# A change to a kernel

A Trainium2 kernel in raw Bass. Each change is traced through the code before it is run; then its result is given, and at the end why.

## The inputs

From the reference program:

~~~python
kernel_name = 'mk_adaln_attn_ffn_d1_seqx_r8_5a3939'
~~~

The reference program's inputs, by name, type and shape:

~~~text
x: float32 [32, 32, 512]
itok_B_0_30: int32 [32]
itok_B_0_7: int32 [32]
L0_cond_weights: float32 [32, 32, 32]
L0_attn_wq: float32 [512, 512]
L0_attn_wk: float32 [512, 512]
L0_attn_wv: float32 [512, 512]
L0_attn_wo: float32 [512, 512]
L0_cond2_W: float32 [512, 512]
L0_cond2_Wr: float32 [8, 512]
L0_cond2_A: float32 [8, 16, 512]
L0_cond2_B: float32 [8, 512, 16]
L0_ffn_up: float32 [16, 32, 128]
L0_ffn_down: float32 [16, 128, 32]
L0_ffn_perm: int32 [512]
~~~

## The kernel

This version passes the check below. Parts that the changes do not touch are left out, as marked.

~~~python
from contextlib import ExitStack
import numpy as np
import concourse.bass as bass
from concourse import mybir
F32 = mybir.dt.float32
F32R = mybir.dt.float32r
I32 = mybir.dt.int32
U32 = mybir.dt.uint32
BF16 = mybir.dt.bfloat16
ALU = mybir.AluOpType
ACT = mybir.ActivationFunctionType
AX_X = mybir.AxisListType.X
P = 128
B, T, D = 32, 32, 512
NH, HD = 32, 16
E, R = 8, 16
FH, FD, FM = 16, 32, 128
LANG_BIAS, SCALING = 5.0, 2.0
KC = D // P
TILES = B * T // P
BT = P // T
GT = 2
G = TILES // GT
# ... lines 24 to 30 stand in the diff
_W = 0
for _name, _n in [("ident", P), ("cos", T), ("sin", T), ("causal", T), ("head", HG), ("seq", BT),
                  ("pos", 1), ("expert", E), ("expert16", E)]:
# ... lines 34 to 36 left out
def constants():
# ... lines 38 to 47 left out
    put("sin", np.where((p % HD < HD // 2)[:, None], -np.sin(by_row), np.sin(by_row)))
    put("causal", np.where(np.arange(T)[None] <= (p % T)[:, None], 0.0, MASKED))
    put("head", (p // HD % HG)[:, None] == np.arange(HG)[None])
    put("seq", (p // T)[:, None] == np.arange(BT)[None])
    put("pos", (p % T)[:, None])
# ... lines 53 to 59 stand in the diff
            return ctx.enter_context(nc.sbuf_tensor(name, shape, dt))
        def sem(name):
            return ctx.enter_context(nc.semaphore(name))
        WT = {n: sb(f"{n}T", [P, 2, KC, D], F32R) for n in ("wq", "wk", "wv", "wo", "w2")}
        aT = sb("aT", [P, 2, KC, P], F32R)
# ... lines 65 to 71 stand in the diff
        xs = sb("xs", [P, XS, GT, D])
        wg = sb("wg", [P, TILES, T])
        wbd = sb("wbd", [P, GT, BT, T])
        xc = sb("xc", [P, 2, KC, N], F32R)
        qr = sb("qr", [P, KC, N])
        kr = sb("kr", [P, KC, N])
        rot = sb("rot", [P, 2, N])
        kbd = sb("kbd", [P, GT, KC, BT, HG * T])
        vz = sb("vz", [P, GT, NH // 2, 3 * HD])
# ... lines 81 to 92 stand in the diff
        act0, act1 = (act[:, r, :, :, :].rearrange("p a b n -> p (a b n)") for r in range(2))
        pbd0 = pbd[:, 0, :, :, :].rearrange("p b c d -> p (b c d)")
        raw = {"wq": rows_of(pbd0), "wk": rows_of(act0), "wv": rows_of(act1), "wo": rows_of(act0)}
# ... lines 96 to 109 stand in the diff
            return 4 * g + i if g else min(i + 1, 3)
        def pT(i):
            return pr[:, (i - 1) % 5, :, :]
        act_flat = act[:, 0, :, :, :].rearrange("p a b n -> p (a b n)")
        lg = act_flat[0:E, 0:N]
# ... lines 115 to 118 left out
        def cut(*shape):
            n = int(np.prod(shape))
            v = small[:, _s[0]:_s[0] + n]
            _s[0] += n
            return v if len(shape) == 1 else v.rearrange("p (a b) -> p a b", a=shape[0])
        mx, sm = cut(4, NH // 2), cut(4, NH // 2)
        langf = cut(TILES)
        bias = cut(TILES, E)
        unused = cut(G)
# ... lines 128 to 134 stand in the diff
        ident = con("ident")
        BANKS = {"A": 2, "S": 2, "F": 4}
        rings = {r: [ctx.enter_context(nc.psum_tensor(f"ps_{r}{i}", [P, 512], F32)) for i in range(n)]
                 for r, n in BANKS.items()}
        full = {r: [sem(f"{r}{i}_full") for i in range(n)] for r, n in BANKS.items()}
        free = {r: [sem(f"{r}{i}_free") for i in range(n)] for r, n in BANKS.items()}
        def A(g, k):
            return "A", 8 * g + k
        def S_scores(g, i):
            return "S", 4 * g + 2 * max(0, g - 1) + i
        def S_down(g, h):
            return "S", 4 * min(g + 2, G) + 2 * g + h
        F_AT = {}
        def f_fill(*names):
            for name in names:
# ... lines 150 to 166 stand in the diff
            return A(G, t) if g == G - 1 else Fi(g, "PV", t)
        def prep(name, k=0):
            return Fi(name, k)
# ... lines 170 to 177 left out
        COND, Q, K_, V = 0, 2, 4, 6
        def bank(item):
            r, n = item
            return rings[r][n % BANKS[r]]
        def wait_free(eng, item):
            r, n = item
            if n >= BANKS[r]:
                eng.wait_ge(free[r][n % BANKS[r]], n // BANKS[r])
        def wait_full(eng, item):
            r, n = item
            eng.wait_ge(full[r][n % BANKS[r]], n // BANKS[r] + 1)
        def wait_read(eng, item):
            r, n = item
            eng.wait_ge(free[r][n % BANKS[r]], n // BANKS[r] + 1)
# ... lines 192 to 203 left out
        def wait_pv(eng, n):
            tile, c = n // 4, n % 4
            if c == 3:
                wait_full(eng, PVi(tile // GT, tile % GT))
            else:
                eng.wait_ge(pv_done, 3 * tile + c + 1)
        def s_full(item):
            return full[item[0]][item[1] % BANKS[item[0]]]
        def s_free(item):
            return free[item[0]][item[1] % BANKS[item[0]]]
        d_x = [sem(f"d_x{g}") for g in range(G)]
# ... lines 215 to 221 stand in the diff
        idx_ready = sem("idx_ready")
        setup = sem("setup")
# ... lines 224 to 230 stand in the diff
        kbd_v, kbd_p, scored = sem("kbd_v"), sem("kbd_p"), sem("scored")
        maxed, exped = sem("maxed"), sem("exped")
        mask_ready = sem("mask_ready")
# ... lines 234 to 252 stand in the diff
            wq_rows = wq.rearrange("(c p) k -> p c k", p=P)
            sp.dma_start(raw["wq"][:, 0:2, :], wq_rows[:, 0:2, :]).then_inc(d_w["wq"], 16)
            load_x(0)
            sp.dma_start(raw["wq"][:, 2:4, :], wq_rows[:, 2:4, :]).then_inc(d_wq2, 16)
            sp.wait_ge(d_wg, 16 * GT)
            load_w("wk")
            load_w("wv")
            sp.wait_ge(d_seq, 16)
            sp.dma_start(rows, seq_rows).then_inc(d_rows, 16)
            load_x(1)
            sp.wait_ge(d_rows, 16)
            sp.dma_start(wg[:, GT:TILES, :],
                         rows.rearrange("(t b) (c d) -> (b c) t d", b=BT, c=T)[:, GT:TILES, :]).then_inc(d_wgs, 16)
            wait_w(sp, "wk")
            load_w("wo")
# ... lines 268 to 291 stand in the diff
            pool.memset(pbd[:, 1, :, :, :], 0.0).then_inc(pbd_zero, 1)
            def cond_rows(t):
                pool.indirect_dma_start(out=wg[:, t, :], out_offset=None,
                                        in_=wcond.rearrange("s c d -> (s c) d"),
                                        in_offset=bass.IndirectOffsetOnAxis(ap=idx[:, t:t + 1], axis=0)
                                        ).then_inc(d_wg, 16)
            def cond_seqs():
                pool.indirect_dma_start(out=seq_rows, out_offset=None,
                                        in_=wcond.rearrange("s c d -> s (c d)"),
                                        in_offset=bass.IndirectOffsetOnAxis(
                                            ap=ids[0:B, 2, 0:1].bitcast(U32), axis=0)
                                        ).then_inc(d_seq, 16)
            def perm_rows():
                for c in range(KC):
                    pool.indirect_dma_start(out=raw_w2b[c], out_offset=None, in_=w2b,
                                            in_offset=bass.IndirectOffsetOnAxis(
                                                ap=permc[:, c:c + 1].bitcast(U32), axis=0)
                                            ).then_inc(d_w["w2b"], 16)
            def rope(g, i):
# ... lines 311 to 313 left out
                pool.tensor_tensor(rv, rv, con("sin").unsqueeze(1).to_broadcast([P, 2 * N // T, T]),
                                   ALU.mult).then_inc(rot_sin, 1)
                pool.wait_ge(rot_sin, ropes_to(g, i))
                wait_read(pool, A(g, (Q, K_)[i // 2] + i % 2))
                pool.tensor_tensor(dst, dst, rv, ALU.add).then_inc(roped, 1)
            def k_blocks(g, t, c):
# ... lines 320 to 326 left out
                pool.tensor_tensor(
# ... lines 328 to 330 left out
                    ALU.mult).then_inc(kbd_p, 1)
            def wo_los():
                for h in range(2):
                    rows = slice(2 * h, 2 * h + 2)
# ... lines 335 to 340 stand in the diff
                pool.tensor_tensor(pr[:, i, :, :], pr[:, i, :, :],
                                   mx[:, i, :].unsqueeze(2).to_broadcast([P, NH // 2, T]),
                                   ALU.mult).then_inc(normed, 1)
# ... lines 344 to 349 left out
            pool.wait_ge(d_w["wk"], 16)
# ... lines 351 to 356 left out
            wait_w(pool, "wq")
            pool.memset(pbd[:, 0, :, :, :], 0.0).then_inc(pbd_zero, 1)
            for g in range(G):
# ... lines 360 to 367 left out
                if g + 1 < G:
                    for i in range(1, 4):
                        rope(g + 1, i)
# ... lines 371 to 376 stand in the diff
                pe.matmul(dst, hi_l, hi_r, start=start, stop=False, skip_group_check=skip)
                pe.matmul(dst, hi_l, lo_r, start=False, stop=False, skip_group_check=skip)
                return pe.matmul(dst, lo_l, hi_r, start=False, stop=stop, skip_group_check=skip)
            def prep_w2(k):
                it = prep("w2", k)
                wait_free(pe, it)
                for c in range(KC):
                    last = pe.transpose(bank(it)[:, P * c:P * c + P], raw_w2b[c][:, P * k:P * k + P], ident)
                last.then_inc(s_full(it), 1)
            def prep_b():
                it = prep("b")
                wait_free(pe, it)
                for c in range(KC):
                    last = pe.transpose(bank(it)[:, P * c:P * c + P], raw_w2b[c][:, D:WB], ident)
                last.then_inc(s_full(it), 1)
            def cond(g, t):
# ... lines 393 to 396 left out
                for c in range(KC):
                    last = pe.matmul(bank(it)[:, P * c:P * c + P], xs[:, g % XS, t, P * c:P * c + P],
                                     wbd[:, t, :, :], start=True, stop=True)
                last.then_inc(s_full(it), 1)
            def qk(g, name, first, i):
                W = WT[name]
                if name == "wq" and i == 0:
                    for t in range(GT):
                        wait_read(pe, A(g, COND + t))
                it = A(g, first + i)
                wait_free(pe, it)
                for h in range(2):
                    c = 2 * i + h
                    for k in range(KC):
                        if g == 0 and c == 0 and k % 2 == 0:
                            wait_w(pe, name, k // 2 + 1)
                        last = mm3(bank(it)[:, N * h:N * h + N],
# ... lines 414 to 416 left out
            def v(g, t):
                it = A(g, V + t)
                wait_free(pe, it)
                W = WT["wv"]
                for k in range(KC):
                    last = mm3(bank(it)[:, :], xc[:, 0, k, P * t:P * t + P], xc[:, 1, k, P * t:P * t + P],
                               W[:, 0, k, :], W[:, 1, k, :], k == 0, k == KC - 1)
                last.then_inc(s_full(it), 1)
            def scores(g, t):
# ... lines 426 to 433 left out
                for c in range(KC):
                    wait_kbd(pe, g, t, c)
                    for b in range(BT):
                        at = P * t + T * b
                        for r in range(2):
                            rows = slice(P // 2 * r, P // 2 * r + P // 2)
                            last = pe.matmul(bank(its[r])[T * b:T * b + T, P * c:P * c + P],
                                             qr[rows, c, at:at + T], kbd[rows, t, c, b, :], start=False, stop=True,
                                             skip_group_check=True)
                            if c == KC - 1 and b == BT - 1:
                                last.then_inc(s_full(its[r]), 1)
                    if c < KC - 1:
                        last.then_inc(scored, 1)
            def pv(g, t, c):
                it = PVi(g, t)
                if c == 0:
                    wait_free(pe, it)
                    wait_read(pe, A(g, V + t))
                n = 8 * g + 4 * t + c
                pe.wait_ge(pbd_a, n // 2 + 1)
                for e in range(2):
                    for j in range(4):
                        last = pe.matmul(bank(it)[32 * j:32 * j + 32, P * c:P * c + P],
                                         vz[:, t, 4 * c + j, HD * e:HD * e + 2 * HD],
# ... lines 458 to 494 stand in the diff
                wait_read(pe, Fi(g, "LR"))
                for t in range(GT):
                    last = pe.transpose(bank(it)[:, E * t:E * t + E], lg[:, P * t:P * t + P], ident[0:E, 0:E])
                last.then_inc(s_full(it), 1)
            def turn_gates(g):
# ... lines 500 to 502 left out
                for t in range(GT):
                    last = pe.transpose(bank(it)[:, P * t:P * t + P],
                                        gex[:, t, :, :].rearrange("p e r -> p (e r)"), ident)
                last.then_inc(s_full(it), 1)
            def experts_base(g, c):
# ... lines 508 to 510 left out
                W, h = WT["w2"], c % 2
# ... lines 512 to 514 left out
            def experts_lora(g, i):
                it = Fi(g, "W", i)
                pe.wait_ge(hg_ready, g + 1)
                for h in range(2):
                    c = 2 * i + h
                    last = mm3(bank(it)[:, N * h:N * h + N], bT[:, 0, P * c:P * c + P], bT[:, 1, P * c:P * c + P],
                               hg[:, 0, :], hg[:, 1, :], False, h == 1, skip=True)
                last.then_inc(s_full(it), 1)
            def ffn_up(g, r):
                wait_read(pe, Fi(g, "W", r))
                for c in (2 * r, 2 * r + 1):
                    for j in range(4):
# ... lines 527 to 529 left out
                        at = slice(FD * j, FD * j + FD)
                        last = pe.matmul(bank(it)[:, N * (c % 2):N * (c % 2) + N], upw[at, c, :], x2[at, c, :],
                                         start=True, stop=True)
                        if c % 2:
                            last.then_inc(s_full(it), 1)
            def ffn_down(g, c):
                it = S_down(g, c // 2)
                if c % 2 == 0:
                    wait_free(pe, it)
                    for j in range(4):
                        wait_read(pe, Fi(g, "UP", c // 2, j))
                for j in range(4):
                    last = pe.matmul(bank(it)[32 * j:32 * j + 32, N * (c % 2):N * (c % 2) + N],
                                     dn[:, 4 * c + j, :], act[:, c // 2, j, c % 2, :],
# ... lines 544 to 562 stand in the diff
            pe.wait_ge(d_cst, 16)
            keep_busy(20)
            cond(0, 0)
# ... lines 566 to 571 left out
            pe.wait_ge(d_w["w2b"], 16 * KC)
# ... lines 573 to 575 left out
            wait_w(pe, "wv")
# ... lines 577 to 582 left out
            for g in range(G):
                more = g + 1 < G
                if g:
# ... lines 586 to 592 stand in the diff
                    turn_logits(g - 1)
                scores(g, 1)
                if g:
# ... lines 596 to 606 left out
                if g == 0:
# ... lines 608 to 619 left out
                    wait_w(pe, "wo")
                elif more:
# ... lines 622 to 628 left out
                    for c in range(KC):
                        pv(g, 0, c)
                    ffn_down(g - 1, 2)
                    ffn_down(g - 1, 3)
# ... lines 633 to 640 stand in the diff
                    pv(g, 0, 1)
                    ffn_up(g - 1, 1)
                    ffn_down(g - 1, 0)
# ... lines 644 to 671 stand in the diff
            for c in range(1, KC):
                experts_base(G - 1, c)
            turn_gates(G - 1)
            experts_lora(G - 1, 0)
            experts_lora(G - 1, 1)
            ffn_up(G - 1, 0)
# ... lines 678 to 686 stand in the diff
                return sc.activation(dst, src, ACT.Copy)
            def w_his(name, src, dst, landed):
                for h, got in enumerate(landed):
                    if got is not None:
                        sc.wait_ge(got, 16)
                    rows = slice(KC // len(landed) * h, KC // len(landed) * h + KC // len(landed))
                    copy(dst[:, 0, rows, :], src[:, rows, :]).then_inc(w_hi, 1)
            def blocks(g):
                sc.wait_ge(d_wgs, 16)
                wait_full(sc, A(g - 1, COND + 1))
# ... lines 697 to 700 left out
            def turned_hi(it, dst):
                wait_full(sc, it)
                copy(dst, bank(it)[:, :]).then_inc(prep_hi, 1)
            def cond_hi(g, t):
                it = A(g, COND + t)
                wait_full(sc, it)
                copy(xc[:, 0, :, P * t:P * t + P], bank(it)[:, :].rearrange("p (c n) -> p c n", c=KC)
                     ).then_inc(xc_hi, 1)
            def v_out(g, t):
                it = A(g, V + t)
                if g == 0 and t == 0:
                    sc.wait_ge(vz_zero, 1)
                if g:
                    wait_full(sc, PVi(g - 1, t))
                wait_full(sc, it)
                dst = vz[:, t, :, :].rearrange("p q (s f) -> p q s f", f=HD)[:, :, 0:3:2, :]
                copy(dst, bank(it)[:, :].rearrange("p (q s f) -> p q s f", s=2, f=HD)).then_inc(s_free(it), 1)
# ... lines 718 to 726 left out
            def h_out(g):
                it = Fi(g, "LH")
                wait_full(sc, it)
                copy(hs, bank(it)[:, 0:N]).then_inc(s_free(it), 1)
            def probs_block(g, t, i):
                n = 4 * g + 2 * t + i
                sc.wait_ge(turned, n + 1)
                if n >= 2:
                    wait_pv(sc, 2 * (n - 2) + 1)
                else:
                    sc.wait_ge(pbd_zero, 2)
                for b in range(BT):
                    at = slice(T * b, T * b + T)
                    last = copy(pbd[at, i, :, b, :], pT(2 * t + i)[at, :, :])
                last.then_inc(pbd_a, 1)
            def split_hi(it, dst, s):
                wait_full(sc, it)
                copy(dst, bank(it)[:, :].rearrange("p (c n) -> p c n", n=dst.shape[-1])).then_inc(s, 1)
            def gelu(g, r):
                for j in range(4):
                    it = Fi(g, "UP", r, j)
                    wait_full(sc, it)
                    if g and j == 0:
                        wait_full(sc, S_down(g - 1, r))
                    sc.activation(act[:, r, j, :, :], bank(it)[:, :].rearrange("p (h n) -> p h n", h=2), ACT.Gelu
                                  ).then_inc(s_free(it), 1)
            def x2_out(g):
                for i in range(2):
                    it = Fi(g, "W", i)
                    wait_full(sc, it)
# ... lines 757 to 767 stand in the diff
            cond_hi(0, 0)
            cond_hi(0, 1)
            w_his("wk", raw["wk"], WT["wk"], (d_w["wk"], None))
            w_his("wv", raw["wv"], WT["wv"], (d_w["wv"], None))
# ... lines 772 to 783 left out
            w_his("a", raw_a, aT, (d_w["a"],))
            w_his("r", raw_r, rT, (d_w["r"],))
            for g in range(G):
                more = g + 1 < G
                if g:
# ... lines 789 to 795 stand in the diff
                    exp(g, 1)
                    gate_exp(g - 1)
                else:
                    probs_block(0, 0, 0)
                    probs_block(0, 0, 1)
# ... lines 801 to 805 left out
                if g:
                    probs_block(g, 0, 0)
                    gelu(g - 1, 0)
# ... lines 809 to 832 stand in the diff
            x2_out(G - 1)
            gelu(G - 1, 0)
            gelu(G - 1, 1)
            y_out(G - 1, 0)
            y_out(G - 1, 1)
        @block.vector
        def _(ve):
            steps = [0]
            def step(ins):
                steps[0] += 1
                ins.then_inc(setup, 1)
                ve.wait_ge(setup, steps[0])
            def split_lo(it, hi, lo, s_hi, n_hi):
                ve.wait_ge(s_hi, n_hi)
                src = bank(it)[:, 0:hi.free_size()]
                if len(hi.shape) == 3:
                    src = src.rearrange("p (c n) -> p c n", n=hi.shape[-1])
                wait_full(ve, it)
                ve.tensor_tensor(lo, src, hi.bitcast(F32), ALU.subtract).then_inc(s_free(it), 1)
            def w_los(name, src, dst, n, halves=(0, 1)):
                for h in halves[:n]:
                    rows = slice(KC // n * h, KC // n * h + KC // n)
                    ve.wait_ge(w_hi, W_AT[name] + h + 1)
                    ve.tensor_tensor(dst[:, 1, rows, :], src[:, rows, :], dst[:, 0, rows, :].bitcast(F32),
                                     ALU.subtract).then_inc(w_lo, 1)
            def w2_los(*ks):
# ... lines 859 to 869 stand in the diff
            def blocks(g):
                ve.wait_ge(*((d_wgs, 16) if g else (d_wg, 16 * GT)))
                if g:
                    wait_full(ve, A(g - 1, COND + 1))
# ... lines 874 to 877 left out
            def rope(g, i):
# ... lines 879 to 887 left out
                half = HD // 2
# ... lines 889 to 891 left out
                ve.tensor_tensor(dst, src.rearrange("p (c d) -> p c d", d=T),
                                 con("cos").unsqueeze(1).to_broadcast([P, 2 * N // T, T]), ALU.mult
                                 ).then_inc(s_free(it), 1)
                if (g, i) == (0, 3):
                    rv = rot_of(g, i).rearrange("p c (b d) -> p (c b) d", d=T)
                    ve.wait_ge(rot_v, 1)
                    ve.tensor_tensor(rv, rv, con("sin").unsqueeze(1).to_broadcast([P, 2 * N // T, T]),
                                     ALU.mult).then_inc(rot_v, 1)
# ... lines 900 to 902 left out
            def k_blocks(g, t, c):
# ... lines 904 to 910 left out
                ve.tensor_tensor(
# ... lines 912 to 914 left out
                    ALU.mult).then_inc(kbd_v, 1)
            def max_shift(g, i):
# ... lines 917 to 922 left out
                ve.tensor_tensor(pr[:, i, :, :], src, mx[:, i, :].unsqueeze(2).to_broadcast([P, NH // 2, T]),
                                 ALU.subtract).then_inc(s_free(it), 1)
            def sums(g, i):
                n = 4 * g + i
                ve.wait_ge(exped, n + 1)
                ve.tensor_reduce(sm[:, i, :], pr[:, i, :, :], AX_X, ALU.add).then_inc(summed, 1)
# ... lines 929 to 934 left out
                ve.transpose(pT(i), pr[:, i, :, :]).then_inc(turned, 1)
            def o_lo(g, t):
# ... lines 937 to 950 stand in the diff
                ve.tensor_copy(lg, bank(it)[0:E, 0:N]).then_inc(s_free(it), 1)
            gsteps = [0]
# ... lines 953 to 956 left out
            def gates_top(g):
# ... lines 958 to 963 left out
                ve.tensor_tensor(L, bank(it)[:, 0:GT * E].rearrange("p (t e) -> p t e", t=GT),
                                 bias[:, GT * g:GT * g + GT, :], ALU.add).then_inc(s_free(it), 1)
# ... lines 966 to 976 left out
                ve.tensor_tensor(e2, m2, m1, ALU.subtract).then_inc(gap, 1)
            def gates_out(g):
# ... lines 979 to 987 left out
                ve.tensor_scalar(gex, cand.unsqueeze(3).to_broadcast([P, GT, E, R]), SCALING, None,
                                 ALU.mult).then_inc(gex_ready, 1)
            def gate_h(g):
                it = Fi(g, "GTR")
                wait_full(ve, it)
                wait_read(ve, Fi(g, "LH"))
                ve.tensor_tensor(hgf, bank(it)[:, 0:N], hs, ALU.mult).then_inc(s_free(it), 1)
                wait_read(ve, it)
# ... lines 996 to 1009 stand in the diff
            step(ve.tensor_copy(langf, ids[:, 1, :]))
            step(ve.tensor_tensor(bias, con("expert").unsqueeze(1).to_broadcast([P, TILES, E]),
                                  langf.unsqueeze(2).to_broadcast([P, TILES, E]), ALU.is_equal))
            step(ve.tensor_scalar(bias, bias, LANG_BIAS, None, ALU.mult))
# ... lines 1014 to 1020 stand in the diff
            cond_lo(0, 0)
            cond_lo(0, 1)
            w_los("wk", raw["wk"], WT["wk"], 2)
# ... lines 1024 to 1043 left out
            for g in range(G):
                more = g + 1 < G
                if g:
# ... lines 1047 to 1053 stand in the diff
                    logits_out(g - 1)
                    gates_top(g - 1)
                    max_shift(g, 2)
# ... lines 1057 to 1081 left out
                if g == 0:
# ... lines 1083 to 1091 left out
                    w_los("a", raw_a, aT, 1)
                    w_los("r", raw_r, rT, 1)
                else:
                    if g + 2 < G:
# ... lines 1096 to 1140 stand in the diff
    of_seq = np.broadcast_to(a["itok_B_0_30"][np.arange(P) % B][:, None], (P, TILES))
    a["ids"] = np.stack([a["itok_B_0_30"][seq_at], a["itok_B_0_7"][seq_at], of_seq], axis=1)
    for n in ("L0_attn_wq", "L0_attn_wk"):
# ... lines 1144 to 1152 left out
def kernel(**inputs):
# ... lines 1154 to 1157 left out
    arrays, args = {}, []
    def give(name, a):
        a = np.ascontiguousarray(a)
        arrays[name] = a
        args.append(nc.dram_tensor(name, a.shape, mybir.dt.from_np(a.dtype), kind="ExternalInput").ap())
    given = laid_out(inputs)
# ... lines 1164 to 1172 stand in the diff
~~~

## The check

Each version is built for the chip and then run in the instruction-level simulator with its race detector on. The run must end, and the outputs must be finite and agree with the reference within bounds. A version can fail by a data race, a semaphore race, a deadlock, NaN or inf, wrong values, a read of memory that it has not written, or a refusal by the build. The simulator fills memory that was never written with NaN and refuses most reads of bytes that still belong to an earlier tile. The race detector takes semaphore waits and drains, with what follows from them, as order. Queue order serves between TensorE's matmuls and transposes, except in the row-tile case below; on another engine it does not order a compute instruction's write after an earlier compute instruction's read, whatever the distance. It also counts as data races, when nothing orders them, two engines on one PSUM bank and 32-partition quadrant, reads included; two matmuls from different row tiles of one tiling mode into one bank and quadrant; and two Pool instructions in which different Q7 cores both read or both write the same 16 partitions, the cores being counted from each operand's start partition. A wait on an engine's compute instruction covers its earlier compute instructions. Most reads of SBUF or PSUM bytes last written under another tensor's name are refused, padding included.

## Change 1, to the kernel above

~~~diff
--- before.py
+++ after.py
@@ -24,7 +24,7 @@
 N = GT * P
 HC = P // HD
 HG = HC // 2
-XS = 3
+XS = 2
 MASKED = -1.0e30
 NEVER = -3.0e38
 _AT = {}
@@ -53,7 +53,7 @@
     put("expert", np.arange(E)[None])
     put("expert16", np.arange(E)[None] + 16)
     return c
-def build(nc, x, who, wcond, wq, wk, wv, wo, w2b, wr, wa, up, down, perm, consts, cols, rows, out):
+def build(nc, x, xT, who, wcond, wq, wk, wv, wo, w2b, wr, wa, up, down, perm, consts, rows, out):
     ctx = ExitStack()
     with ctx:
         def sb(name, shape, dt=F32):
@@ -65,7 +65,6 @@
         rT = sb("rT", [P, 2, KC, E], F32R)
         bT = sb("bT", [P, 2, D], F32R)
         dn = sb("dn", [P, FH, FD])
-        unperm = sb("unperm", [P, KC, D], F32R)
         cst = sb("cst", [P, CW])
         mask_b = sb("mask_b", [P, T], BF16)
         ident_b = sb("ident_b", [P, P], BF16)
@@ -81,12 +80,15 @@
         pr = sb("pr", [P, 5, NH // 2, T])
         pbd = sb("pbd", [P, 2, NH // 2, BT, T])
         x1 = sb("x1", [P, 2, KC, N], F32R)
-        y2 = sb("y2", [P, 2, KC, N], F32R)
+        xt = sb("xt", [P, 2, KC, N])
+        hg = sb("hg", [P, 2, N], F32R)
+        y = sb("y", [P, KC, N])
         x2 = sb("x2", [P, KC, N])
         act = sb("act", [P, 2, 4, 2, N])
         small = sb("small", [P, 348])
         idx = sb("idx", [P, TILES], U32)
         permc = sb("permc", [P, KC], I32)
+        row_at = sb("row_at", [P, G, KC], U32)
         upw = sb("upw", [P, KC, FM])
         def rows_of(tile):
             return tile.rearrange("p (c k) -> p c k", c=KC)
@@ -96,14 +98,12 @@
         rot_odd = x2[:, 2:4, :]
         kbd1 = kbd[:, 1, :, :, :].rearrange("p c b k -> p (c b k)")
         WB = D + P
-        raw_w2b = [xs[:, 2, :, :].rearrange("p c d -> p (c d)")[:, 0:WB]] + [kbd1[:, WB * c:WB * c + WB]
+        raw_w2b = [xt[:, 1, :, :].rearrange("p c n -> p (c n)")[:, 0:WB]] + [kbd1[:, WB * c:WB * c + WB]
                                                                             for c in range(KC - 1)]
         raw_a = rows_of(x2[:, 0:2, :].rearrange("p a n -> p (a n)"))
         seq_rows = kr[0:B, :, :].rearrange("p c n -> p (c n)")
-        col_no = act1[:, 0:D]
-        raw_r = rows_of(act1[:, D:D + KC * E])
-        attn = x1
-        hg = y2[:, :, 0, :]
+        raw_r = rows_of(act1[:, 0:KC * E])
+        attn = xc
         def rot_of(g, i):
             return rot_odd if g == 0 and i % 2 else rot[:, :, :]
         def ropes_to(g, i):
@@ -128,7 +128,6 @@
         L, eq, cand, oh1, oh2 = (cut(GT, E) for _ in range(5))
         L2 = cut(GT, E)
         m1, m2, i1, e2, g1, g2 = (cut(GT) for _ in range(6))
-        permf = cut(KC)
         ids = sb("ids", [P, 3, TILES], I32)
         def con(name):
             return cst[:, _AT[name][0]:_AT[name][1]]
@@ -150,17 +149,15 @@
                 F_AT[name] = len(F_AT)
         f_fill(("w2", 0), ("w2", 1), ("w2", 2), ("b", 0), ("w2", 3))
         def f_ffn(g):
-            f_fill((g, "XT", 1), (g, "LR"), (g, "LH"), (g, "W", 0), (g, "LT"), (g, "W", 1), (g, "GTR"))
+            f_fill((g, "LR"), (g, "LH"), (g, "W", 0), (g, "LT"), (g, "W", 1), (g, "GTR"))
             f_fill(*((g, "UP", r, j) for r in range(2) for j in range(4)))
-        f_fill((0, "PV", 0), (0, "PV", 1), (0, "WO", 0), (0, "WO", 1), (0, "XT", 0))
+        f_fill((0, "PV", 0), (0, "PV", 1), (0, "WO", 0), (0, "WO", 1))
         for _g in range(1, G - 1):
             f_ffn(_g - 1)
-            f_fill((_g, "PV", 0), (_g, "PV", 1), (_g - 1, "UN", 0), (_g - 1, "UN", 1), (_g, "WO", 0),
-                   (_g, "WO", 1), (_g, "XT", 0))
+            f_fill((_g, "PV", 0), (_g, "PV", 1), (_g, "WO", 0), (_g, "WO", 1))
         f_ffn(G - 2)
-        f_fill((G - 1, "WO", 0), (G - 2, "UN", 0), (G - 1, "XT", 0), (G - 2, "UN", 1), (G - 1, "WO", 1))
+        f_fill((G - 1, "WO", 0), (G - 1, "WO", 1))
         f_ffn(G - 1)
-        f_fill((G - 1, "UN", 0), (G - 1, "UN", 1))
         def Fi(*name):
             return "F", F_AT[name]
         def PVi(g, t):
@@ -215,7 +212,9 @@
         d_cst, d_ids, d_permc = sem("d_cst"), sem("d_ids"), sem("d_permc")
         d_w = {n: sem(f"d_{n}") for n in ("wq", "wk", "wv", "wo", "w2b", "a", "r")}
         d_seq, d_rows = sem("d_seq"), sem("d_rows")
-        d_wq2, d_cols = sem("d_wq2"), sem("d_cols")
+        d_wq2 = sem("d_wq2")
+        d_xt = [sem(f"d_xt{g}") for g in range(G)]
+        d_x1 = [sem(f"d_x1_{g}") for g in range(G)]
         d_up, d_dn, d_wg, d_wgs = sem("d_up"), sem("d_dn"), sem("d_wg"), sem("d_wgs")
         w_hi, w_lo, wo_lo = sem("w_hi"), sem("w_lo"), sem("wo_lo")
         d_out = [sem(f"d_out{g}") for g in range(G)]
@@ -224,7 +223,7 @@
         wbd_ready = sem("wbd_ready")
         vz_zero = sem("vz_zero")
         prep_hi = sem("prep_hi")
-        unperm_ready = sem("unperm_ready")
+        rows_ready = sem("rows_ready")
         xc_hi = sem("xc_hi")
         rot_shuf, rot_sin, roped = sem("rot_shuf"), sem("rot_sin"), sem("roped")
         rot_v, roped_v = sem("rot_v"), sem("roped_v")
@@ -234,19 +233,21 @@
         summed, recip, normed, turned = sem("summed"), sem("recip"), sem("normed"), sem("turned")
         pbd_zero, pbd_a, pv_done = sem("pbd_zero"), sem("pbd_a"), sem("pv_done")
         o_hi = sem("o_hi")
-        x1_hi = sem("x1_hi")
+        x1_hi, x1_low = sem("x1_hi"), sem("x1_low")
         gstep, gex_ready = sem("gstep"), sem("gex_ready")
         gap, gexp = sem("gap"), sem("gexp")
         hg_hi, hg_ready = sem("hg_hi"), sem("hg_ready")
-        y_hi = sem("y_hi")
+        y_ready = sem("y_ready")
         x_d = x.rearrange("(g t b) c d -> g (b c) t d", g=G, t=GT)
-        out_d = out.rearrange("(g t b) c d -> g (b c) t d", g=G, t=GT)
+        out_d = out.rearrange("(g c p) n -> g p c n", g=G, p=P)
         w_d = {"wq": wq, "wk": wk, "wv": wv, "wo": wo}
         block = ctx.enter_context(nc.Block())
         @block.sync
         def _(sp):
             def load_x(g):
                 sp.dma_start(xs[:, g % XS, :, :], x_d[g]).then_inc(d_x[g], 16)
+            def load_xt(g):
+                sp.dma_start(xt[:, g % 2, :, :], xT[g]).then_inc(d_xt[g], 16)
             def load_w(name):
                 sp.dma_start(raw[name], w_d[name].rearrange("(c p) k -> p c k", p=P)).then_inc(d_w[name], 16)
             sp.dma_start(cst[:, :], consts).then_inc(d_cst, 16)
@@ -268,24 +269,26 @@
             sp.dma_start(raw_a, wa.rearrange("(c p) k -> p c k", p=P)).then_inc(d_w["a"], 16)
             sp.dma_start(upw[:, :, :], up).then_inc(d_up, 16)
             sp.dma_start(dn[:, :, :], down).then_inc(d_dn, 16)
+            wait_full(sp, A(0, COND + 1))
+            load_x(2)
+            load_xt(0)
             wait_w(sp, "wv")
-            sp.dma_start(col_no, cols).then_inc(d_cols, 16)
             with nc.allow_non_contiguous_dma(reason="the router's eight columns, once"):
                 sp.dma_start(raw_r, wr.rearrange("(c p) k -> p c k", p=P)).then_inc(d_w["r"], 16)
             wait_full(sp, prep("w2", KC - 1))
-            load_x(2)
+            load_xt(1)
+            wait_full(sp, A(1, COND + 1))
+            load_x(3)
             for g in range(G):
-                for t in range(GT):
-                    wait_read(sp, Fi(g, "UN", t))
-                    if g == G - 1:
-                        sp.dma_start(out_d[g, :, t, :], xs[:, g % XS, t, :]).then_inc(d_out[g], 16)
-                if g < G - 1:
-                    sp.dma_start(out_d[g], xs[:, g % XS, :, :]).then_inc(d_out[g], 16)
-                if g + XS < G:
-                    sp.wait_ge(d_out[g], 16)
-                    load_x(g + XS)
+                for i in range(2):
+                    wait_read(sp, Fi(g, "WO", i))
+                sp.dma_start(out_d[g], xt[:, g % 2, :, :]).then_inc(d_x1[g], 16)
+                if g + 2 < G:
+                    sp.wait_ge(d_x1[g], 16)
+                    sp.wait_ge(x1_low, 2 * g + 2)
+                    load_xt(g + 2)
             for g in range(G):
-                sp.wait_ge(d_out[g], 16 * GT if g == G - 1 else 16)
+                sp.wait_ge(d_out[g], 16 * KC)
         @block.gpsimd
         def _(pool):
             pool.memset(vz[:, :, :, :], 0.0).then_inc(vz_zero, 1)
@@ -335,6 +338,15 @@
                     pool.wait_ge(w_hi, W_AT["wo"] + h + 1)
                     pool.tensor_tensor(WT["wo"][:, 1, rows, :], raw["wo"][:, rows, :],
                                        WT["wo"][:, 0, rows, :].bitcast(F32), ALU.subtract).then_inc(wo_lo, 1)
+            def add_rows(g):
+                pool.wait_ge(rows_ready, G)
+                pool.wait_ge(d_x1[g], 16)
+                for c in range(KC):
+                    wait_read(pool, S_down(g, c // 2))
+                    pool.indirect_dma_start(out=out, out_offset=bass.IndirectOffsetOnAxis(
+                                                ap=row_at[:, g, c:c + 1], axis=0),
+                                            in_=y[:, c, :], in_offset=None, compute_op=ALU.add
+                                            ).then_inc(d_out[g], 16)
             def norm(g, i):
                 n = 4 * g + i
                 pool.wait_ge(recip, n + 1)
@@ -371,6 +383,9 @@
                     for t in range(GT):
                         k_blocks(g + 1, t, 1)
                         k_blocks(g + 1, t, 3)
+                if g:
+                    add_rows(g - 1)
+            add_rows(G - 1)
         @block.tensor
         def _(pe):
             def mm3(dst, hi_l, lo_l, hi_r, lo_r, start, stop, skip=False):
@@ -458,37 +473,31 @@
                                          pbd[:, c // 2, HC * (c % 2) + 2 * j + e, :, :],
                                          start=(e == 0), stop=(e == 1), skip_group_check=True)
                 last.then_inc(pv_done if c < KC - 1 else s_full(it), 1)
-            def wo_proj(g, t):
-                it = Fi(g, "WO", t)
+            def wo_proj(g, i):
+                it = Fi(g, "WO", i)
                 wait_free(pe, it)
-                wait_read(pe, PVi(g, t))
+                for t in range(GT):
+                    wait_read(pe, PVi(g, t))
                 W, o = WT["wo"], attn
-                for k in range(KC):
-                    last = mm3(bank(it)[:, :], o[:, 0, k, P * t:P * t + P], o[:, 1, k, P * t:P * t + P],
-                               W[:, 0, k, :], W[:, 1, k, :], k == 0, k == KC - 1)
-                last.then_inc(s_full(it), 1)
-            def turn_x1(g, t):
-                it = Fi(g, "XT", t)
-                wait_free(pe, it)
-                wait_read(pe, Fi(g, "WO", t))
-                for c in range(KC):
-                    last = pe.transpose(bank(it)[:, P * c:P * c + P], xs[:, g % XS, t, P * c:P * c + P], ident)
+                for h in range(2):
+                    c = 2 * i + h
+                    for k in range(KC):
+                        last = mm3(bank(it)[:, N * h:N * h + N],
+                                   W[:, 0, k, P * c:P * c + P], W[:, 1, k, P * c:P * c + P],
+                                   o[:, 0, k, :], o[:, 1, k, :], k == 0, k == KC - 1)
                 last.then_inc(s_full(it), 1)
             def lora_down(g):
-                it = Fi(g, "LR")
-                wait_free(pe, it)
-                for t in range(GT):
-                    wait_read(pe, Fi(g, "XT", t))
-                for k in range(KC):
-                    last = mm3(bank(it)[0:E, 0:N], rT[:, 0, k, :], rT[:, 1, k, :],
-                               x1[:, 0, k, :], x1[:, 1, k, :], k == 0, k == KC - 1)
-                last.then_inc(s_full(it), 1)
-                it = Fi(g, "LH")
-                wait_free(pe, it)
-                for k in range(KC):
-                    last = mm3(bank(it)[:, 0:N], aT[:, 0, k, :], aT[:, 1, k, :], x1[:, 0, k, :], x1[:, 1, k, :],
-                               k == 0, k == KC - 1)
-                last.then_inc(s_full(it), 1)
+                lr, lh = Fi(g, "LR"), Fi(g, "LH")
+                wait_free(pe, lr)
+                wait_free(pe, lh)
+                for i in range(2):
+                    pe.wait_ge(x1_low, 2 * g + i + 1)
+                    for it, m, w in ((lr, E, rT), (lh, P, aT)):
+                        for k in (2 * i, 2 * i + 1):
+                            last = mm3(bank(it)[0:m, 0:N], w[:, 0, k, :], w[:, 1, k, :],
+                                       x1[:, 0, k, :], x1[:, 1, k, :], k == 0, k == KC - 1)
+                        if i == 1:
+                            last.then_inc(s_full(it), 1)
             def turn_logits(g):
                 it = Fi(g, "LT")
                 wait_free(pe, it)
@@ -544,19 +553,6 @@
                                      start=True, stop=True)
                 if c % 2:
                     last.then_inc(s_full(it), 1)
-            def unpermute(g, t, halves=(0, 1)):
-                it = Fi(g, "UN", t)
-                for i in halves:
-                    if i == 0:
-                        wait_free(pe, it)
-                    wait_read(pe, S_down(g, i))
-                    for c in (2 * i, 2 * i + 1):
-                        for part in range(2):
-                            last = pe.matmul(bank(it)[:, :], y2[:, part, c, P * t:P * t + P], unperm[:, c, :],
-                                             start=(c == 0 and part == 0), stop=(c == KC - 1 and part == 1),
-                                             skip_group_check=True)
-                    if i == 1:
-                        last.then_inc(s_full(it), 1)
             def keep_busy(n):
                 for _ in range(n):
                     pe.matmul(rings["S"][0][:, 0:P], ident, ident, start=True, stop=True)
@@ -586,7 +582,6 @@
                     if more:
                         cond(g + 1, 0)
                         cond(g + 1, 1)
-                    turn_x1(g - 1, 1)
                     scores(g, 0)
                     lora_down(g - 1)
                     experts_base(g - 1, 0)
@@ -633,8 +628,6 @@
                     v(g + 1, 1)
                     for c in range(KC):
                         pv(g, 1, c)
-                    unpermute(g - 1, 0)
-                    unpermute(g - 1, 1)
                 else:
                     ffn_up(g - 1, 0)
                     pv(g, 0, 0)
@@ -644,28 +637,18 @@
                     ffn_down(g - 1, 1)
                     pv(g, 0, 2)
                     pv(g, 0, 3)
+                    for c in range(KC):
+                        pv(g, 1, c)
                     ffn_down(g - 1, 2)
                     ffn_down(g - 1, 3)
                 wo_proj(g, 0)
-                if not more:
-                    pv(g, 1, 0)
-                    pv(g, 1, 1)
-                    unpermute(g - 1, 0)
-                    turn_x1(g, 0)
-                    pv(g, 1, 2)
-                    pv(g, 1, 3)
-                    unpermute(g - 1, 1)
                 wo_proj(g, 1)
-                if more:
-                    turn_x1(g, 0)
                 if g == 0:
                     wait_read(pe, prep("w2", KC - 1))
                     wait_read(pe, prep("b"))
                     wait_w(pe, "r", 1)
-                    pe.wait_ge(unperm_ready, KC)
                     pe.wait_ge(d_up, 16)
                     pe.wait_ge(d_dn, 16)
-            turn_x1(G - 1, 1)
             lora_down(G - 1)
             experts_base(G - 1, 0)
             turn_logits(G - 1)
@@ -678,9 +661,6 @@
             ffn_up(G - 1, 1)
             for c in range(KC):
                 ffn_down(G - 1, c)
-            for half in range(2):
-                for t in range(GT):
-                    unpermute(G - 1, t, (half,))
         @block.scalar
         def _(sc):
             def copy(dst, src):
@@ -757,11 +737,19 @@
                     copy(x2[:, 2 * i:2 * i + 2, :], bank(it)[:, :].rearrange("p (c n) -> p c n", n=N)
                          ).then_inc(s_free(it), 1)
             def y_out(g, i):
-                split_hi(S_down(g, i), y2[:, 0, 2 * i:2 * i + 2, :], y_hi)
+                it = S_down(g, i)
+                wait_full(sc, it)
+                if g:
+                    sc.wait_ge(d_out[g - 1], 16 * KC)
+                copy(y[:, 2 * i:2 * i + 2, :], bank(it)[:, :].rearrange("p (c n) -> p c n", n=N)
+                     ).then_inc(s_free(it), 1)
             def o_out(g, t):
+                if g + 1 < G:
+                    wait_full(sc, A(g + 1, V + t))
                 split_hi(PVi(g, t), attn[:, 0, :, P * t:P * t + P], o_hi)
-            def x1_out(g, t):
-                split_hi(Fi(g, "XT", t), x1[:, 0, :, P * t:P * t + P], x1_hi)
+            def x1_out(g, i):
+                wait_read(sc, Fi(g, "WO", i))
+                copy(x1[:, 0, 2 * i:2 * i + 2, :], xt[:, g % 2, 2 * i:2 * i + 2, :]).then_inc(x1_hi, 1)
             sc.dma_start(ids[:, :, :], who).then_inc(d_ids, 16)
             sc.dma_start(permc[:, :], perm).then_inc(d_permc, 16)
             w_his("wq", raw["wq"], WT["wq"], (d_w["wq"], d_wq2))
@@ -789,7 +777,6 @@
                     if more:
                         cond_hi(g + 1, 0)
                         cond_hi(g + 1, 1)
-                    x1_out(g - 1, 1)
                 if g:
                     exp(g, 0)
                     h_out(g - 1)
@@ -809,24 +796,24 @@
                     probs_block(g, 0, 1)
                     gelu(g - 1, 1)
                     y_out(g - 1, 0)
-                if more:
-                    probs_block(g, 1, 0)
-                o_out(g, 0)
-                if more:
+                probs_block(g, 1, 0)
+                if more and g:
+                    o_out(g, 0)
                     v_out(g + 1, 0)
-                if g:
                     y_out(g - 1, 1)
-                if not more:
-                    probs_block(g, 1, 0)
+                elif more:
+                    v_out(g + 1, 0)
+                    o_out(g, 0)
+                else:
+                    o_out(g, 0)
                 probs_block(g, 1, 1)
                 if more:
                     v_out(g + 1, 1)
-                else:
-                    x1_out(g, 0)
                 o_out(g, 1)
-                if more:
-                    x1_out(g, 0)
-            x1_out(G - 1, 1)
+                if not more:
+                    y_out(g - 1, 1)
+                x1_out(g, 0)
+                x1_out(g, 1)
             h_out(G - 1)
             gate_exp(G - 1)
             gelu_table(G - 1)
@@ -859,11 +846,6 @@
                 for k in ks:
                     split_lo(prep("w2", k), WT["w2"][:, 0, k, :], WT["w2"][:, 1, k, :], prep_hi,
                              k + 1 if k < KC - 1 else KC + 1)
-            def unpermuter():
-                ve.wait_ge(d_cols, 16)
-                for c in range(KC):
-                    ve.tensor_scalar(unperm[:, c, :], col_no, permf[:, c:c + 1], None, ALU.is_equal
-                                     ).then_inc(unperm_ready, 1)
             def cond_lo(g, t):
                 at = slice(P * t, P * t + P)
                 split_lo(A(g, COND + t), xc[:, 0, :, at], xc[:, 1, :, at], xc_hi, GT * g + t + 1)
@@ -937,14 +919,18 @@
                 at = slice(P * t, P * t + P)
                 o = attn
                 split_lo(PVi(g, t), o[:, 0, :, at], o[:, 1, :, at], o_hi, GT * g + t + 1)
-            def add_x(g, t):
-                it = Fi(g, "WO", t)
+            def add_x(g, i):
+                it = Fi(g, "WO", i)
+                half = xt[:, g % 2, 2 * i:2 * i + 2, :]
                 wait_full(ve, it)
-                ve.tensor_tensor(xs[:, g % XS, t, :], bank(it)[:, :], xs[:, g % XS, t, :], ALU.add
+                ve.wait_ge(d_xt[g], 16)
+                ve.tensor_tensor(half, bank(it)[:, :].rearrange("p (c n) -> p c n", n=N), half, ALU.add
                                  ).then_inc(s_free(it), 1)
-            def x1_lo(g, t):
-                at = slice(P * t, P * t + P)
-                split_lo(Fi(g, "XT", t), x1[:, 0, :, at], x1[:, 1, :, at], x1_hi, GT * g + t + 1)
+            def x1_lo(g, i):
+                at = slice(2 * i, 2 * i + 2)
+                ve.wait_ge(x1_hi, 2 * g + i + 1)
+                ve.tensor_tensor(x1[:, 1, at, :], xt[:, g % 2, at, :], x1[:, 0, at, :].bitcast(F32), ALU.subtract
+                                 ).then_inc(x1_low, 1)
             def logits_out(g):
                 it = Fi(g, "LR")
                 wait_full(ve, it)
@@ -996,14 +982,6 @@
                 ve.tensor_copy(hg[:, 0, :], hgf).then_inc(hg_hi, 1)
                 ve.wait_ge(hg_hi, g + 1)
                 ve.tensor_tensor(hg[:, 1, :], hgf, hg[:, 0, :].bitcast(F32), ALU.subtract).then_inc(hg_ready, 1)
-            def y_lo(g, i):
-                at = slice(2 * i, 2 * i + 2)
-                split_lo(S_down(g, i), y2[:, 0, at, :], y2[:, 1, at, :], y_hi, 2 * g + i + 1)
-            def add_ffn(g, t):
-                it = Fi(g, "UN", t)
-                wait_full(ve, it)
-                ve.tensor_tensor(xs[:, g % XS, t, :], bank(it)[:, :], xs[:, g % XS, t, :], ALU.add
-                                 ).then_inc(s_free(it), 1)
             ve.wait_ge(d_ids, 16)
             ve.wait_ge(d_cst, 16)
             ve.tensor_scalar(idx[:, :], ids[:, 0, :], float(T), con("pos"), ALU.mult, ALU.add).then_inc(idx_ready, 1)
@@ -1014,7 +992,9 @@
             ve.tensor_copy(mask_b[:, :], con("causal")).then_inc(mask_ready, 1)
             ve.tensor_copy(ident_b[:, :], ident).then_inc(mask_ready, 1)
             ve.wait_ge(d_permc, 16)
-            step(ve.tensor_copy(permf, permc[:, :]))
+            for g in range(G):
+                ve.tensor_scalar(row_at[:, g, :], permc[:, :], 1.0, float(D * g), ALU.mult, ALU.add
+                                 ).then_inc(rows_ready, 1)
             w_los("wq", raw["wq"], WT["wq"], 2, (0,))
             blocks(0)
             w_los("wq", raw["wq"], WT["wq"], 2, (1,))
@@ -1047,7 +1027,6 @@
                     if more:
                         cond_lo(g + 1, 0)
                         cond_lo(g + 1, 1)
-                    x1_lo(g - 1, 1)
                 if g:
                     max_shift(g, 0)
                     max_shift(g, 1)
@@ -1096,45 +1075,25 @@
                         blocks(g + 2)
                     if more:
                         rope(g + 1, 2)
-                    y_lo(g - 1, 0)
                     if more:
                         rope(g + 1, 3)
                         for t in range(GT):
                             k_blocks(g + 1, t, 0)
                             k_blocks(g + 1, t, 2)
                     o_lo(g, 0)
-                    y_lo(g - 1, 1)
-                    if more:
-                        o_lo(g, 1)
-                if more:
-                    if g:
-                        add_ffn(g - 1, 0)
-                        add_ffn(g - 1, 1)
-                    add_x(g, 0)
-                    add_x(g, 1)
-                    x1_lo(g, 0)
-                    if g == 0:
-                        unpermuter()
-                else:
-                    add_x(g, 0)
-                    add_ffn(g - 1, 0)
-                    x1_lo(g, 0)
                     o_lo(g, 1)
-                    add_ffn(g - 1, 1)
-                    add_x(g, 1)
-            x1_lo(G - 1, 1)
+                for i in range(2):
+                    add_x(g, i)
+                    x1_lo(g, i)
             logits_out(G - 1)
             gates_top(G - 1)
             gates_out(G - 1)
             gate_h(G - 1)
-            y_lo(G - 1, 0)
-            y_lo(G - 1, 1)
-            add_ffn(G - 1, 0)
-            add_ffn(G - 1, 1)
-_INS = ["x", "ids", "L0_cond_weights", "L0_attn_wq", "L0_attn_wk", "L0_attn_wv", "L0_attn_wo", "w2b",
+_INS = ["x", "xT", "ids", "L0_cond_weights", "L0_attn_wq", "L0_attn_wk", "L0_attn_wv", "L0_attn_wo", "w2b",
         "L0_cond2_Wr", "L0_cond2_A", "L0_ffn_up", "L0_ffn_down", "L0_ffn_perm"]
 def laid_out(inputs):
     a = {n: np.asarray(inputs[n]) for n in inputs}
+    a["xT"] = a["x"].reshape(G, N, KC, P).transpose(0, 3, 2, 1)
     heads = np.array([(16 * r + 4 * c + h) * HD + d for c in range(KC) for r in range(2) for h in range(HG)
                       for d in range(HD)])
     seq_at = (BT * np.arange(TILES)[None] + (np.arange(P) // T)[:, None])
@@ -1164,9 +1123,8 @@
     for name in _INS:
         give(f"in_{name}", given[name])
     give("constants", constants())
-    give("columns", np.broadcast_to(np.arange(D, dtype=np.float32), (P, D)))
     args.append(nc.dram_tensor("rows", (B, T * T), F32, kind="Internal").ap())
-    args.append(nc.dram_tensor("out_0", (B, T, D), F32, kind="ExternalOutput").ap())
+    args.append(nc.dram_tensor("out_0", (G * D, N), F32, kind="ExternalOutput").ap())
     build(nc, *args)
     r = _run(nc, [arrays], core_ids=[0])
-    return r.results[0]["out_0"]
+    return np.ascontiguousarray(np.asarray(r.results[0]["out_0"]).reshape(G, D, N).transpose(0, 2, 1).reshape(B, T, D))
~~~

### Trace

1. The hunks, in diff order:
   - `XS` goes 3 to 2. `build` gains `xT` and loses `cols`. `unperm`, `y2` and `permf` go. `xt`, `hg`, `y` and `row_at` come.
   - `raw_w2b[0]` moves to `xt[:, 1]`, `raw_r` moves to `act1[:, 0:32]`, and `attn` becomes `xc`.
   - Ring F loses XT and UN. Semaphores `d_xt`, `d_x1`, `rows_ready`, `x1_low` come.
   - Sync changes its x loads, adds xT loads, and stores x1 into `out`.
   - Pool adds `add_rows`, accumulating scatters into `out`.
   - PE gets a transposed `wo_proj` and an interleaved `lora_down`; `turn_x1` and `unpermute` go.
   - ACT gets new `y_out`, `o_out`, `x1_out` and a new order.
   - DVE gets new `add_x` and `x1_lo`, row indices, and loses `y_lo`, `add_ffn` and `unpermuter`.
   - The host transposes x and the output.

2. Space. Per partition: `unperm` frees 8 KiB, `y2` 8 KiB, one `xs` slot 4 KiB. `xt` costs 8 KiB, `hg` 2 KiB, `y` 4 KiB, `row_at` 64 bytes. The total shrinks by nearly 6 KiB. The `small` cuts only shrink.

3. Layout. `xT` is x as (G,N,KC,P) transposed to (G,P,KC,N), so `xT[g]` is [128,4,256]. Token index 128t+p matches `xs`. `wo_proj` takes `W[:, 0, k, P * c:P * c + P]` as stationary and `o[:, 0, k, :]` as moving, giving output features by 256 tokens; h=0 finishes before h=1 starts in its bank. `out_d` puts feature 128c+p of group g at row 512g+128c+p. The host undoes it with (G,D,N) to (G,N,D). The arguments line up: constants, rows, out.

4. Permutation. The old matrix put chunk row p of c at column `permf[p,c]`. Now `row_at[:, g, c]` is perm + 512g, at most 2047, exact in fp32, written as U32 like `idx`. `add_rows` waits `rows_ready` at G=4, which is every increment. Within a group the rows are distinct because perm is a permutation. Accumulation is issued from GpSimd, as the Trainium skill's DMA page requires, and that page's warning about repeated indices is not triggered.

5. Can an accumulate meet the x1 store? Sync stores `xt` into `out_d[g]` after both WO items are read, incrementing `d_x1[g]` by 16. Pool executes `pool.wait_ge(d_x1[g], 16)` first. Other groups use rows from a different 512-row range. The four accumulates in flight touch disjoint rows, so actual bytes do not overlap. How the detector views dynamic addresses is not shown; by bytes there is no conflict.

6. `y`. `y_out(g, i)` waits for `d_out[g - 1]` at 64, all four scatters, before overwriting. Pool waits on S_down(g, c//2) being read, whose increment is the copy into `y`. S_down(0,0)=8 gives free[S][0] ≥ 5; S_down(0,1)=9 gives free[S][1] ≥ 5. `y_lo` formerly made that increment and is gone, so it still occurs once. Scores(2,0)=10 waits for 5 too, so increments from DVE and ACT on one semaphore stay in series.

7. xt slots. Slot 1 first holds `raw_w2b[0]` (640 of 1024 columns). `load_xt(1)` follows the full of ("w2",3), the last transpose among the prep items by ring order. `load_xt(g + 2)` waits `d_x1[g]` (the store's read) and `x1_low` 2g+2. That DVE step itself waited `x1_hi` 2g+2, so ACT's reads are covered. `add_x` waits `d_xt[g]`; `x1_out` waits its free; `x1_lo` waits `x1_hi`, which also covers DVE's own earlier write.

8. xs slots. x(2) enters slot 0 after A(0,COND+1) is full, x(3) enters slot 1 after A(1,COND+1) is full. Each wait covers PE's reads of that slot. No printed line now reads `xs` after cond.

9. Does `attn = xc` clobber the next group's input? In trip 1, xc holds group 2. `o_out(1, t)` waits A(2,V+t) full; qk(2) items number before V, and v(2,t) reads only half t. So the half is dead. `wo_proj(1)` then reads it. Trip 2's cond_hi(3) waits A(3,COND+t), issued on PE after `wo_proj(1)`. PE completes matmuls in order. `o_lo` is covered through `o_hi`. Trip 3 has no next V, but PV(3,t) full is later than v(3) and `wo_proj(2)`. Data order closes.

10. Does that V wait create a cycle? In trips 1 and 2 DVE runs rope(g+1,2) and rope(g+1,3) before `o_lo(g, 0)`, so ring A frees for V. ACT already waited V(g+1,0) in `v_out` before `probs_block(g, 1, 1)`. For g=0, ACT has `v_out(1, 0)` before `o_out(0, 0)`; the position of DVE's `o_lo(0, 0)` against rope(1,2) is in omitted lines, so no cycle is shown there.

11. Ring F. Prep takes 0-4, PV(0) 5-6, WO(0) 7-8, LR9 LH10 W0 11 LT12 W1 13 GTR14, UP 15-22, PV(1) 23-24, WO(1) 25-26. Group 1's FFN takes 27-40, PV(2) 41-42, WO(2) 43-44, group 2's FFN 45-58, WO(3) 59-60, group 3's FFN 61-74. LR9 waits on PV5 and LH10 on PV6, both freed by `o_lo`; W1 13 waits on LR9, freed by `logits_out`. WO 59 waits on UP 55, WO 60 on UP 56, freed by `gelu(2, 1)`. UP's four row tiles always fall in four distinct banks. No item precedes its predecessor.

12. `lora_down` keeps two accumulation groups open, in different banks (9%4=1, 10%4=2), so no `first_mm` clears the other. It waits `x1_low` 2g+1 then 2g+2. Rewriting x1 for g follows WO(g), issued after the printed readers for g-1.

13. Last trip. probs_block(3,1,0) has n=14 and waits `pv_done` 3*6+2=20, met by pv(3,0,1). pv(3,1,0) needs `pbd_a` 15; pv(3,1,2) needs 16 after `o_out(3, 0)`, whose PV(3,0) is complete earlier on PE. `y_out(2, 1)` follows `o_out(3, 1)`, matching ffn_down(2,2) and (2,3) placed after pv(3,1). Does `y_out(2, 0)` hang on `d_out[1]`? Pool's add_rows(1) ends trip 2 and needs y_out(1,1), in ACT's trip 2. `y_out(3, 0)` needs add_rows(2), which ends Pool's trip 3. No cycle.

14. `raw_r` lands after `wait_w(sp, "wv")`; gelu on act1 comes after PE's `wait_w(pe, "r", 1)`. `hg` is written from GTR(g), after PE's experts_lora(g-1). Both close.

15. Forecast: no printed fault. The riskiest new accesses are the scatter-adds into `out`, closed by `pool.wait_ge(d_x1[g], 16)` with disjoint rows, and `attn` on `xc`, closed by `wait_full(sc, A(g + 1, V + t))`. Doubt remains over the unseen DVE order in trip 0 and the detector's view of indirect writes. A pass is expected.

Verdict before the run: it passes the check (chance of passing: 80 in 100).

### Result

The version passed the check.

## Why change 1 passed

A near version deadlocked:

~~~text
DeadlockException: Deadlock detected!
simulate(): machine quiescent with 34 timeline(s) still parked — deadlock:
  core 0 I-1444: parked on SemWait { wait: SyncWait { sync_type: semaphore, id: 110, ant_name: Some("S0_free"), wait_mode: sem_ge_imm, wait_value: Some(5), wait_reg: None }, receive_overhead_ns: 29 }
  core 0 I-259: parked on SemWait { wait: SyncWait { sync_type: semaphore, id: 171, ant_name: Some("recip"), wait_mode: sem_ge_imm, wait_value: Some(9), wait_reg: None }, receive_overhead_ns: 35 }
[cut]
~~~

From that version to this one:

~~~diff
--- before.py
+++ after.py
@@ -343,5 +343,5 @@
                 pool.wait_ge(d_x1[g], 16)
                 for c in range(KC):
-                    pool.wait_ge(y_ready, 2 * g + c // 2 + 1)
+                    wait_read(pool, S_down(g, c // 2))
                     pool.indirect_dma_start(out=out, out_offset=bass.IndirectOffsetOnAxis(
                                                 ap=row_at[:, g, c:c + 1], axis=0),
@@ -743,5 +743,5 @@
                     sc.wait_ge(d_out[g - 1], 16 * KC)
                 copy(y[:, 2 * i:2 * i + 2, :], bank(it)[:, :].rearrange("p (c n) -> p c n", n=N)
-                     ).then_inc(y_ready, 1)
+                     ).then_inc(s_free(it), 1)
             def o_out(g, t):
                 if g + 1 < G:
~~~

The easiest place to break was the release of the down-projection banks. The removed `y_lo` had made that release through `split_lo`, which ends in `.then_inc(s_free(it), 1)`. With it gone, `y_out` is the only reader of `S_down`, so its copy must do the increment: `).then_inc(s_free(it), 1)`.

`S_down(0, 0)` is item 8 of a two-bank ring. Items 0, 2, 4, 6 and 8 are the first five users of bank 0. `S_scores(2, 0)` is item 10, and `wait_free` asks for 10 // 2 = 5 increments.

In the near version the copy incremented `y_ready` instead, so `S0_free` stopped at 4. The message shows a wait on `S0_free` for 5. The wait on `recip` for 9 fits `norm(2, 0)`, since n + 1 = 9: likely Pool waiting for the softmax of scores that never came.

The same increment now serves Pool: `wait_read(pool, S_down(g, c // 2))` also asks for 5 at g = 0. It therefore holds the scatter until that half of `y` is written. `S_down(0, 1)`, item 9, does the same on bank 1. The deciding rule is in the code: each ring item must give exactly one free increment.

On a chip. No chip run of this version is shown, and a pass in the simulator leaves that open.

The trace in hindsight. The forecast was right. Step 6 decided it: it named the lost `y_lo` increment, put it in `y_out`, and recounted items 8, 9 and 10 with the wait for 5. 

The recount agrees elsewhere: 20 KiB freed against 14 KiB plus 64 bytes added, ring F items 0 to 74, `pv_done` 20, `pbd_a` 15 and 16, and top row 2047.

Step 10 left DVE's trip 0 order open, on left-out lines; the pass settles that no deadlock arises there in the simulator. Step 5's doubt about how the detector treats indirect writes is settled only so far as it reported no race here. The row-disjointness itself rests on the perm input being a permutation, as step 4 said.

To carry over. When a change removes one of the readers of a PSUM ring item, find which instruction gave the free increment and check that exactly one remaining reader, after the last read, gives it. Then count it against the next `wait_free` on that bank.
